# A change to a kernel

A Trainium2 kernel in Tile for eight cores. Each change is traced through the code before it is run; then its result is given, and at the end why.

## The inputs

From the reference program:

~~~python
kernel_name = 'mk_adaln_ffn_d1_seqx_r4_b1276e'
~~~

The reference program's inputs, by name, type and shape, before any split over the cores:

~~~text
x: bfloat16 [4, 512, 512]
fside_BxSxS_0: bfloat16 [4, 512, 512]
cond_512: bfloat16 [4, 128]
L0_cond_w: bfloat16 [512]
L0_cond_u: bfloat16 [512]
L0_ffn_gate_w: bfloat16 [32, 512]
L0_ffn_bias_corr: bfloat16 [32]
L0_ffn_up_w: bfloat16 [32, 256, 512]
L0_ffn_down_w: bfloat16 [32, 512, 256]
L0_ffn_shared_up_w: bfloat16 [1024, 512]
L0_ffn_shared_down_w: bfloat16 [512, 1024]
~~~

## The kernel

This version passes the check below. Parts that the changes do not touch are left out, as marked.

~~~python
import numpy as np
from concourse import mybir
import concourse.bass as bass
from concourse.libnrt import ArmIdentity, get_dma_mask_from_physical
A = mybir.AluOpType
AF = mybir.ActivationFunctionType
BF = mybir.dt.bfloat16
F16 = mybir.dt.float16
F32 = mybir.dt.float32
I32 = mybir.dt.int32
ALL = [list(range(8))]
CORES = ("core_a", "core_b", "hbm")
LN_FLOOR = float(np.log(1e-8))
NT = 2048
DUMP = NT + 1
def input_shard_spec():
    return {
        "x": (("core_a", "core_b"), "hbm", None),
        "fside_BxSxS_0": (("core_a", "core_b"), None, None),
        "cond_512": (("core_a", "core_b"), None),
        "L0_ffn_up_w": (CORES, None, None),
        "L0_ffn_down_w": (CORES, None, None),
    }
def _consts():
    p = np.arange(128)
    ident = np.eye(128)
# ... lines 27 to 36 left out
    ch = np.concatenate([hi, lo, sel.reshape(128, 512), blk.reshape(128, 64), tok], 1)
# ... lines 38 to 41 left out
    cf = np.concatenate([tiny[None].repeat(128, 0), reset.reshape(1, 64).repeat(128, 0), dump], 1)
# ... lines 43 to 48 left out
def kernel(tc, ins, outs):
    nc = tc.nc
    out = outs[0]
    pa_of = {arm.logical: arm.pa for arm in (ArmIdentity(k, n=128) for k in range(128))}
    ins = {k: v[tuple(slice(None) for _ in v.shape)] for k, v in ins.items()}
    cb_np, ch_np, cf_np, half_np = _consts()
    cb_d = nc.inline_tensor(cb_np.astype(mybir.dt.np(BF)), name="cb")
    ch_d = nc.inline_tensor(ch_np.astype(np.float16), name="ch")
    cf_d = nc.inline_tensor(cf_np.astype(np.float32), name="cf")
    half_d = nc.inline_tensor(half_np.astype(mybir.dt.np(BF)), name="halfc")
# ... lines 59 to 62 left out
    sup, sdn = ins["L0_ffn_shared_up_w"], ins["L0_ffn_shared_down_w"]
    PE, ACT, DVE, POOL = (
        mybir.EngineType.PE, mybir.EngineType.Activation, mybir.EngineType.DVE, mybir.EngineType.Pool,
    )
    with (
        tc.sbuf_pool(name="sb", bufs=1) as sb,
        tc.psum_pool(name="ps", bufs=1) as ps,
        tc.tile_pool(name="dr", bufs=1, space=bass.MemoryType.DRAM) as dr,
        tc.manual_schedule(engines={PE, ACT, DVE, POOL, mybir.EngineType.SP}),
    ):
        nc.scalar.preload_act_table_set("natural_log_exp_and_others")
        pid = nc.sync.partition_id()
        hsel = nc.sync.snap(pid % 2)
        fo = sb.tile([128, 2, 512], BF, name="fo")
        fm = sb.tile([128, 2, 512], BF, name="fm")
        xs = sb.tile([128, 2, 512], BF, name="xs")
        hc = sb.tile([128, 258], BF, name="hc")
        flag = sb.tile([128, 2], F32, name="flag")
        cb = sb.tile([128, 384], BF, name="cb_s")
        ch = sb.tile([128, 736], F16, name="ch_s")
        val = sb.tile([128, 2, 64], F16, name="val")
        cf = sb.tile([128, 104], F32, name="cf_s")
        cond_b = sb.tile([128, 128], BF, name="cond_b")
        wu = sb.tile([8, 128], BF, name="wu")
        gw = sb.tile([32, 512], BF, name="gw")
        bias_b = sb.tile([128, 32], BF, name="bias_b")
        nc.scalar.dma_start(out=cond_b[:], in_=cond.to_broadcast([128, 128]))
        nc.scalar.dma_start(out=wu[0:4, :], in_=w_i.rearrange("(c p) -> c p", p=128))
        nc.scalar.dma_start(out=cb[:], in_=cb_d[:, :])
        nc.sync.dma_start(out=hc[:], in_=half_d[bass.ds(hsel, 1), :, :].rearrange("o p f -> (o p) f"))
        nc.sync.dma_start(
            out=fo[:], in_=fs[0, bass.ds((1 - hsel) * 256, 256), :].rearrange("(a p) d -> p a d", p=128)
        )
        nc.sync.dma_start(
            out=fm[:], in_=fs[0, bass.ds(hsel * 256, 256), :].rearrange("(a p) d -> p a d", p=128)
        )
        nc.sync.dma_start(out=xs[:], in_=x[0].rearrange("(a p) d -> p a d", p=128))
        nc.gpsimd.dma_start(out=wu[4:8, :], in_=u_i.rearrange("(c p) -> c p", p=128))
        nc.sync.dma_start(out=gw[:], in_=gate[:, :])
        nc.sync.dma_start(out=bias_b[:], in_=bias.unsqueeze(0).to_broadcast([128, 32]))
        ident, nlater, ones_b = cb[:, 0:128], cb[:, 128:256], cb[:, 256:384]
        sup_n = sb.tile([128, 8, 512], BF, name="sup_n")
        sdn_n = sb.tile([128, 4, 1024], BF, name="sdn_n")
        up_n = [sb.tile([128, 2, 512], BF, name=f"up_n{e}") for e in range(4)]
        dn_n = [sb.tile([128, 4, 256], BF, name=f"dn_n{e}") for e in range(4)]
        nc.sync.dma_start(out=sup_n[:], in_=sup[:, :].rearrange("(a p) d -> p a d", p=128))
        for e in range(4):
            nc.sync.dma_start(out=up_n[e][:], in_=up_w[e].rearrange("(a p) d -> p a d", p=128))
            nc.sync.dma_start(out=dn_n[e][:], in_=dn_w[e].rearrange("(a p) d -> p a d", p=128))
        nc.sync.dma_start(out=cf[:], in_=cf_d[:, :])
        nc.sync.dma_start(out=ch[:], in_=ch_d[:, 0:736])
        nc.sync.dma_start(out=val[:, 0, :], in_=ch_d[:, 736:800])
        nc.sync.dma_start(out=sdn_n[:], in_=sdn[:, :].rearrange("(a p) d -> p a d", p=128))
        yd = dr.tile([NT + 1 + 256, 512], BF, name="yd")
        part = dr.tile([NT + 1 + 256, 512], BF, name="part")
        zer = sb.tile([128, 2, 512], BF, name="zer")
        wrm = sb.tile([128, 256], BF, name="wrm")
        nc.vector.memset(wrm[:], 0.0)
        w_ps = ps.tile([128, 256], F32, name="w_ps", tag="tr", bufs=2)
        for q in range(12):
            nc.tensor.matmul(w_ps[:], lhsT=wrm[:, 0:128], rhs=wrm[:], start=True, stop=True)
        nc.gpsimd.memset(zer[:], 0.0)
        for q in range(8):
            nc.sync.dma_start(
                out=part[1 + 256 * q : 257 + 256 * q, :].rearrange("(a p) d -> p a d", p=128), in_=zer[:]
            )
        nc.sync.dma_start(out=part[DUMP : DUMP + 256, :].rearrange("(a p) d -> p a d", p=128), in_=zer[:])
        nc.sync.dma_start(out=yd[DUMP : DUMP + 256, :].rearrange("(a p) d -> p a d", p=128), in_=zer[:])
        s0 = sb.tile([128, 4], F32, name="s0")
        tfv = sb.tile([128, 1], F32, name="tfv")
        mixv = sb.tile([128, 2], F32, name="mixv")
        lmix = sb.tile([128, 2], F32, name="lmix")
        ewc = sb.tile([128, 4], F32, name="ewc")
        ucol = sb.tile([128, 4], F32, name="ucol")
        c30 = sb.tile([128, 1], F32, name="c30")
        nc.vector.memset(c30[:], 30.0)
        lndc = sb.tile([128, 4], F32, name="lndc")
        dcol = sb.tile([128, 4], F32, name="dcol")
# ... lines 141 to 143 left out
        wu_ps = ps.tile([128, 8], BF, name="wu_ps", tag="sm")
# ... lines 145 to 157 left out
        jl = sb.tile([128, 4, 256], F32, name="jl")
        def d_jl(c, eng):
            eng.tensor_scalar(out=jl[:, c, :], in0=hc[:, 0:256], scalar1=lndc[:, c : c + 1], scalar2=None, op0=A.mult)
        nc.vector.tensor_copy(out=flag[:], in_=hc[:, 256:258])
        d_jl(0, nc.vector)
        d_jl(1, nc.vector)
        fill = [w_ps]
        def keep_warm(n):
            for q in range(n):
                nc.tensor.matmul(fill[0][:], lhsT=wrm[:, 0:128], rhs=wrm[:], start=True, stop=True)
        idf = sb.tile([128, 128], F32, name="idf")
        ko_ps = ps.tile([128, 4, 256], BF, name="ko_ps", tag="tr", bufs=2)
        km_ps = ps.tile([128, 4, 256], BF, name="km_ps", tag="st", bufs=3)
        k_ps = ps.tile([128, 4, 256], BF, name="k_ps", tag="st", bufs=3)
        x_ps = ps.tile([128, 4, 256], BF, name="x_ps", tag="st", bufs=3)
        kmn = sb.tile([128, 2, 512], BF, name="kmn")
        xcl = sb.tile([128, 2, 512], BF, name="xcl")
        def flip(dst, src):
            for c in range(4):
                for a in range(2):
                    nc.tensor.transpose(
                        dst[:, c, a * 128 : a * 128 + 128], src[:, a, c * 128 : c * 128 + 128], ident
                    )
        flip(ko_ps, fo)
        arg = sb.tile([128, 4, 256], F32, name="arg")
        pw = sb.tile([128, 4, 256], F32, name="pw")
        car = sb.tile([128, 4, 2], F32, name="car")
        carF = sb.tile([128, 4, 2], F32, name="carF")
        fb = sb.tile([128, 2, 4, 2, 256], F32, name="fb", tag="b16b")
        fw, bw = fb[:, 0], fb[:, 1]
        src = sb.tile([128, 4, 2, 256], F32, name="src")
        own = sb.tile([128, 4, 2, 256], F32, name="own")
        work = sb.tile([128, 2, 4, 256], F32, name="work")
        lsg, eu = work[:, 0], work[:, 1]
        zz = sb.tile([128, 4, 256], F32, name="zz")
        y32 = sb.tile([128, 4, 256], F32, name="y32")
        y16 = sb.tile([128, 4, 256], BF, name="y16")
        kc = sb.tile([128, 4, 256], BF, name="kc")
        gT = sb.tile([128, 4, 32], F32, name="gT")
        def d_arg(c):
            nc.vector.scalar_tensor_tensor(arg[:, c, :], ko_ps[:, c, :], 30.0, jl[:, c, :], A.min, A.add)
            nc.scalar.activation(pw[:, c, :], arg[:, c, :], AF.Exp, accum_out=car[:, c, 1:2])
        def d_car(c0):
            for c in (c0, c0 + 1):
                nc.vector.scalar_tensor_tensor(
                    arg[:, c, :], pw[:, c, :], 1.0, ko_ps[:, c, :], A.mult, A.mult, accum_out=car[:, c, 0:1]
                )
            cs = slice(c0, c0 + 2)
            nc.vector.tensor_scalar(out=carF[:, cs], in0=car[:, cs], scalar1=flag[:, 0:1], scalar2=None, op0=A.mult)
            nc.vector.scalar_tensor_tensor(
                bw[:, cs, :, 255], car[:, cs], flag[:, 1:2], dcol[:, cs].unsqueeze(2).to_broadcast([128, 2, 2]),
                A.mult, A.mult,
            )
        def a_src(c0):
            cs = slice(c0, c0 + 2)
            nc.scalar.activation(src[:, cs, 1, :], km_ps[:, cs, :], AF.Exp)
        def a_kc(c0):
            nc.scalar.copy(kc[:, c0 : c0 + 2, :], k_ps[:, c0 : c0 + 2, :])
        def a_eu(c):
            nc.scalar.activation(eu[:, c, :], k_ps[:, c, :], AF.Relu, scale=-1.0, bias=ucol[:, c : c + 1])
            nc.scalar.activation(eu[:, c, :], eu[:, c, :], AF.Exp, scale=-1.0, bias=c30[:])
        def a_lsg(c0):
            cs = slice(c0, c0 + 2)
            nc.scalar.activation(lsg[:, cs], x_ps[:, cs], AF.Exp, scale=-1.0)
            nc.scalar.activation(lsg[:, cs], lsg[:, cs], AF.Ln, bias=1.0)
        def p_src(c):
            nc.gpsimd.tensor_tensor(out=src[:, c, 0, :], in0=src[:, c, 1, :], in1=kc[:, c, :], op=A.mult)
        def p_own(c):
            nc.gpsimd.tensor_tensor(out=own[:, c, 0, :], in0=eu[:, c, :], in1=kc[:, c, :], op=A.mult)
        def p_add(c, n):
            other = eu[:, c, :] if n else own[:, c, 0, :]
            nc.gpsimd.tensor_tensor(out=own[:, c, n, :], in0=other, in1=fw[:, c, n, :], op=A.add)
        def scan_f(c, n):
            nc.vector.tensor_tensor_scan(
                fw[:, c, n, :], dcol[:, c : c + 1].to_broadcast([128, 256]), src[:, c, n, :], carF[:, c, n : n + 1],
                A.mult, A.add,
            )
        def scan_b(c, n):
            nc.vector.tensor_tensor_scan(
                bw[:, c, n, 254::-1], src[:, c, n, 255:0:-1], dcol[:, c : c + 1].to_broadcast([128, 255]),
                bw[:, c, n, 255:256], A.add, A.mult,
            )
        sums = {}
        def add_up(c, n):
            t = ps.tile([128, 256], F32, name=f"sum{n}", tag=f"acc{n}")
            sums[c, n] = t
            terms = (own, bw)
            for q, term in enumerate(terms):
                nc.tensor.matmul(t[:], lhsT=idf[:], rhs=term[:, c, n, :], start=(q == 0), stop=(q == len(terms) - 1))
        lg_ps = ps.tile([128, 2, 32], F32, name="lg_ps", tag="sm")
        yst = {}
        def d_zz(c):
            nc.vector.scalar_tensor_tensor(zz[:, c, :], arg[:, c, :], LN_FLOOR, lsg[:, c, :], A.max, A.add)
            nc.scalar.activation(zz[:, c, :], zz[:, c, :], AF.Exp, scale=-1.0, bias=lmix[:, 1:2])
        def d_y(c, total=None):
            total = sums[c, 0][:] if total is None else total
            nc.vector.tensor_tensor(out=y32[:, c, :], in0=total, in1=zz[:, c, :], op=A.mult)
            for a in range(2):
                nc.tensor.matmul(
                    lg_ps[:, a, :], lhsT=y32[:, c, a * 128 : a * 128 + 128], rhs=gT[:, c, :],
                    start=(c == 0 and a == 0), stop=(c == 3 and a == 1), skip_group_check=True,
                )
            nc.scalar.copy(y16[:, c, :], y32[:, c, :])
        def y_flip(c):
            if c == 0:
                yst[0] = ps.tile([128, 2, 512], BF, name="y_ps", tag="st", bufs=3)
            for a in range(2):
                nc.tensor.transpose(
                    yst[0][:, a, c * 128 : c * 128 + 128], y16[:, c, a * 128 : a * 128 + 128], ident
                )
        supT = sb.tile([128, 4, 1024], BF, name="supT")
        sdnT = sb.tile([128, 8, 512], BF, name="sdnT")
        upT = [sb.tile([128, 4, 256], BF, name=f"upT{e}") for e in range(4)]
        dnT = [sb.tile([128, 2, 512], BF, name=f"dnT{e}") for e in range(4)]
        def evict(eng, dst, tp):
            if eng is nc.scalar:
                nc.scalar.copy(dst, tp)
            else:
                nc.vector.tensor_copy(out=dst, in_=tp)
        def w_sup(c):
            tp = ps.tile([128, 1024], BF, name="tp", tag="tr", bufs=2)
            for q in range(8):
                nc.tensor.transpose(tp[:, q * 128 : q * 128 + 128], sup_n[:, q, c * 128 : c * 128 + 128], ident)
            return tp
        def w_sup_out(c, tp, eng=nc.scalar):
            evict(eng, supT[:, c, :], tp[:])
        def w_sdn(q2, eng=nc.scalar):
            tp = ps.tile([128, 2, 512], BF, name="tp", tag="tr", bufs=2)
            for q in range(2):
                for c in range(4):
                    hq = 2 * q2 + q
                    nc.tensor.transpose(
                        tp[:, q, c * 128 : c * 128 + 128], sdn_n[:, c, hq * 128 : hq * 128 + 128], ident
                    )
            evict(eng, sdnT[:, 2 * q2 : 2 * q2 + 2, :], tp[:])
        def w_up(e, eng=nc.scalar):
            tp = ps.tile([128, 4, 256], BF, name="tp", tag="tr", bufs=2)
            for c in range(4):
                for h in range(2):
                    nc.tensor.transpose(
                        tp[:, c, h * 128 : h * 128 + 128], up_n[e][:, h, c * 128 : c * 128 + 128], ident
                    )
            evict(eng, upT[e][:], tp[:])
        def w_dn(e, eng=nc.scalar):
            tp = ps.tile([128, 2, 512], BF, name="tp", tag="tr", bufs=2)
            for h in range(2):
                for c in range(4):
                    nc.tensor.transpose(
                        tp[:, h, c * 128 : c * 128 + 128], dn_n[e][:, c, h * 128 : h * 128 + 128], ident
                    )
            evict(eng, dnT[e][:], tp[:])
        keep_warm(3)
        nc.vector.tensor_scalar(out=kmn[:], in0=fm[:], scalar1=30.0, scalar2=None, op0=A.min)
        flip(km_ps, kmn)
        d_arg(0)
        d_arg(1)
        flip(k_ps, fm)
        nc.gpsimd.tensor_copy(out=idf[:], in_=ident)
        d_jl(2, nc.gpsimd)
        d_jl(3, nc.gpsimd)
        d_car(0)
        a_src(0)
        a_kc(0)
        a_eu(0)
# ... lines 322 to 329 left out
        flip(x_ps, xcl)
        keep_warm(8)
        g_ps = ps.tile([128, 4, 32], BF, name="g_ps", tag="tr", bufs=2)
        for c in range(4):
            nc.tensor.transpose(g_ps[:, c, :], gw[:, c * 128 : c * 128 + 128], ident[0:32, 0:32])
        scan_b(0, 1)
        d_arg(2)
        d_arg(3)
        add_up(0, 1)
        a_lsg(0)
        nc.scalar.copy(gT[:], g_ps[:])
        a_src(2)
        scan_f(0, 0)
        p_add(0, 0)
# ... lines 344 to 350 left out
        fill[0] = ps.tile([128, 256], F32, name="f_ps", tag="tr", bufs=2)
        keep_warm(4)
        tps = {}
        for c in range(1, 4):
# ... lines 355 to 358 left out
            scan_b(c, 1)
            d_zz(c - 1)
            if c == 1:
                a_eu(3)
                a_lsg(2)
            else:
                w_sup_out(c - 2, tps[c - 2])
            add_up(c, 1)
            scan_f(c, 0)
# ... lines 368 to 370 left out
            if c < 2:
                p_src(c + 2)
            nc.scalar.activation(arg[:, c, :], sums[c, 1][:], AF.Ln)
            if c < 3:
                keep_warm(2)
            d_y(c - 1)
            if c == 3:
                d_zz(3)
            scan_b(c, 0)
            if c < 3:
                add_up(c, 0)
            tps[c - 1] = w_sup(c - 1)
            y_flip(c - 1)
        w_sup_out(2, tps[2])
        keep_warm(4)
        nc.vector.tensor_tensor(out=own[:, 3, 0, :], in0=own[:, 3, 0, :], in1=fw[:, 3, 0, :], op=A.add)
        nc.vector.tensor_tensor(out=own[:, 3, 0, :], in0=own[:, 3, 0, :], in1=bw[:, 3, 0, :], op=A.add)
        d_y(3, own[:, 3, 0, :])
        y_flip(3)
        ysend = sb.tile([128, 2, 512], BF, name="ysend")
        ydv = yd[1 : NT + 1, :].rearrange("(r a p) d -> p r a d", r=8, a=2)
        wall = sb.tile([128, 8, 2, 4], F32, name="wall")
        wsend = sb.tile([128, 8, 2, 4], F32, name="wsend")
        r1 = sb.tile([128, 2, 32], F32, name="r1")
        sc = sb.tile([128, 2, 32], F32, name="sc")
        scc = sb.tile([128, 2, 8, 4], F32, name="scc")
# ... lines 397 to 406 left out
        hi = sb.tile([128, 16, 2], F32, name="hi")
        pr = sb.tile([128, 16, 2], F32, name="pr")
        g1 = sb.tile([128, 16], F32, name="g1")
        g2 = sb.tile([128, 16], F32, name="g2")
        gs = sb.tile([128, 2, 8], F32, name="gs")
# ... lines 412 to 417 left out
        mx = sb.tile([128, 2, 8], F32, name="mx")
        gm = sb.tile([128, 2, 8], F32, name="gm")
        mk = sb.tile([128, 2, 32], F32, name="mk")
# ... lines 421 to 430 left out
        mx2 = sb.tile([128, 2, 8], F32, name="mx2")
        wt = sb.tile([128, 2, 32], F32, name="wt")
        wsum = sb.tile([128, 2], F32, name="wsum")
        for a in range(2):
            nc.vector.max(mx2[:, a, :], mk[:, a, :])
        for a in range(2):
            nc.vector.scalar_tensor_tensor(
                wt[:, a, :], mk[:, a, :], mx2[:, a, 3:4], sc[:, a, :], A.is_ge, A.mult, accum_out=wsum[:, a : a + 1]
            )
        nc.vector.tensor_scalar(out=wsum[:], in0=wsum[:], scalar1=1e-20, scalar2=None, op0=A.add)
        nc.vector.reciprocal(wsum[:], wsum[:])
        for a in range(2):
            nc.vector.tensor_scalar(
                out=wsend[:, :, a, :], in0=wt[:, a, :].rearrange("p (s e) -> p s e", e=4),
                scalar1=wsum[:, a : a + 1], scalar2=2.5, op0=A.mult, op1=A.mult,
            )
        hsh = sb.tile([128, 8, 256], BF, name="hsh")
        def s_up(q2):
            h_ps = ps.tile([128, 2, 256], F32, name="h_ps", tag="st", bufs=3)
            for q in range(2):
                hq = 2 * q2 + q
                for c in range(4):
                    nc.tensor.matmul(
                        h_ps[:, q, :], lhsT=supT[:, c, hq * 128 : hq * 128 + 128], rhs=y16[:, c, :],
                        start=(c == 0), stop=(c == 3),
                    )
            hr = sb.tile([128, 2, 256], BF, name="hr", bufs=2)
            nc.scalar.activation(hr[:], h_ps[:], AF.Relu)
            nc.gpsimd.tensor_tensor(out=hsh[:, 2 * q2 : 2 * q2 + 2, :], in0=hr[:], in1=hr[:], op=A.mult)
        ccx = tc.collective(replica_groups=ALL, shared_outs=[yd[:], wall[:]], sems=2)
        with ccx as cc:
# ... lines 462 to 474 left out
            )
            cc.wait_inc(cc.sems[1], incw, acquire=[wall[:]])
            cc.wait_inc(cc.sems[0], incy, acquire=[yd[:]])
        w_dn(0)
        s_up(1)
        w_up(1, nc.vector)
        s_up(2)
        w_dn(1, nc.vector)
        wv = wall[:].rearrange("p r a e -> p (r a) e")
        wT = wall[:].rearrange("p r a e -> p e (r a)")
        mb = sb.tile([128, 4, 16], BF, name="mb")
        pb = sb.tile([128, 4, 16], BF, name="pb")
        un = sb.tile([128, 4, 16], F32, name="un")
# ... lines 488 to 491 left out
        nc.scalar.copy(val[:, 1, :], wv.rearrange("p i e -> p (i e)"))
        nc.vector.tensor_scalar(out=un[:], in0=wT, scalar1=0.0, scalar2=1024.0, op0=A.is_le, op1=A.mult)
        pos_ps = ps.tile([128, 4, 16], F32, name="pos_ps", tag="sm")
        nc.tensor.matmul(pos_ps[:], lhsT=nlater, rhs=mb[:], start=True, stop=False)
        nc.tensor.matmul(pos_ps[:], lhsT=ones_b, rhs=pb[:], start=False, stop=True)
        s_up(3)
        w_up(2)
        w_dn(2)
        posi = sb.tile([128, 16, 4], I32, name="posi")
        ab = sb.tile([128, 2, 64], I32, name="ab")
        ah = sb.tile([128, 2, 64], F16, name="ah")
        nc.vector.tensor_tensor(out=posi[:].rearrange("p i e -> p e i"), in0=pos_ps[:], in1=un[:], op=A.add)
        pf = posi[:].rearrange("p i e -> p (i e)")
        nc.vector.tensor_scalar(out=ab[:, 1, :], in0=pf, scalar1=7, scalar2=None, op0=A.bitwise_and)
        nc.vector.tensor_scalar(out=ab[:, 0, :], in0=pf, scalar1=3, scalar2=None, op0=A.arith_shift_right)
        nc.vector.tensor_copy(out=ah[:], in_=ab[:])
        oa = sb.tile([128, 16, 32, 4], F16, name="oa")
        ob = sb.tile([128, 16, 8, 4], F16, name="ob")
        rb = sb.tile([128, 2, 16, 8, 4], F16, name="rb")
        nc.vector.tensor_tensor(
            out=ob[:], in0=ah[:, 1, :].rearrange("p (i e) -> p i e", e=4).unsqueeze(2).to_broadcast([128, 16, 8, 4]),
            in1=ch[:, 128:160].rearrange("p (b e) -> p b e", e=4).unsqueeze(1).to_broadcast([128, 16, 8, 4]),
            op=A.is_equal,
        )
        for s in range(2):
            nc.vector.tensor_tensor(
                out=rb[:, s], in0=ob[:],
                in1=val[:, s, :].rearrange("p (i e) -> p i e", e=4).unsqueeze(2).to_broadcast([128, 16, 8, 4]),
                op=A.mult,
            )
        for q in range(2):
            sl = slice(8 * q, 8 * q + 8)
            nc.vector.tensor_tensor(
                out=oa[:, sl],
                in0=ah[:, 0, 32 * q : 32 * q + 32].rearrange("p (i e) -> p i e", e=4).unsqueeze(2).to_broadcast([128, 8, 32, 4]),
                in1=ch[:, 0:128].rearrange("p (a e) -> p a e", e=4).unsqueeze(1).to_broadcast([128, 8, 32, 4]),
                op=A.is_equal,
            )
        t_ps = ps.tile([128, 64], F32, name="t_ps", tag="sm")
        for i in range(16):
            nc.tensor.matmul(
                t_ps[:], lhsT=oa[:, i].rearrange("p a e -> p (a e)"), rhs=rb[:, :, i].rearrange("p s b e -> p s (b e)"),
                start=(i == 0), stop=(i == 15),
            )
        tm = sb.tile([128, 2, 2, 4, 4], F16, name="tm")
        nc.vector.tensor_tensor(
            out=tm[:].rearrange("p s h l e -> p (s h l e)"), in0=t_ps[:], in1=ch[:, 672:736], op=A.mult
        )
        i_ps = ps.tile([128, 16], F32, name="i_ps", tag="sm")
        for g in range(4):
            nc.tensor.matmul(
                i_ps[:], lhsT=ch[:, 160 + 128 * g : 288 + 128 * g],
                rhs=tm[:, :, :, g, :].rearrange("p s h e -> p (s h) e"), start=(g == 0), stop=(g == 3),
            )
        emp = sb.tile([128, 8], F32, name="emp")
        idx = sb.tile([128, 8], I32, name="idx")
        wsl = sb.tile([128, 8], F32, name="wsl")
        nc.vector.scalar_tensor_tensor(emp[:], i_ps[:, 0:8], 0.0, cf[:, 96:104], A.is_equal, A.mult)
        nc.vector.tensor_tensor(out=idx[:], in0=i_ps[:, 0:8], in1=emp[:], op=A.add)
        nc.vector.tensor_copy(out=wsl[:], in_=i_ps[:, 8:16])
        w_up(3)
        w_dn(3, nc.vector)
        w_sdn(0)
        w_sdn(1, nc.vector)
        acc = {}
        def s_down(a, hqs):
            if a not in acc:
                acc[a] = ps.tile([128, 512], F32, name=f"acc{a}", tag=f"acc{a}")
            for hq in hqs:
                nc.tensor.matmul(
                    acc[a][:], lhsT=hsh[:, hq, a * 128 : a * 128 + 128], rhs=sdnT[:, hq, :],
                    start=(hq == 0), stop=False,
                )
            if 7 in hqs:
                nc.tensor.matmul(acc[a][:], lhsT=ident, rhs=xs[:, a, :], start=False, stop=True)
        xe, xeT, he = {}, {}, {}
        SYNC = mybir.DependencyInfo(mybir.DependencyClass.Sync, mybir.DependencyReason.DATA)
        def gather(j):
            xe[j] = sb.tile([128, 512], BF, name="xe", bufs=8)
            nc.gpsimd.indirect_dma_start(
                out=xe[j][:], out_offset=None, in_=yd[:],
                in_offset=bass.IndirectOffsetOnAxis(ap=idx[:, j : j + 1], axis=0),
            )
        def e_flip(j):
            xt_ps = ps.tile([128, 4, 128], BF, name="xt_ps", tag="tr", bufs=2)
            xeT[j] = sb.tile([128, 4, 128], BF, name="xeT", bufs=3)
            for c in range(4):
                nc.tensor.transpose(xt_ps[:, c, :], xe[j][:, c * 128 : c * 128 + 128], ident)
            nc.vector.tensor_copy(out=xeT[j][:], in_=xt_ps[:])
        def e_up(j):
            e = j % 4
            he[j] = sb.tile([128, 2, 128], BF, name="he", bufs=3)
            hr = sb.tile([128, 2, 128], BF, name="hr2", bufs=2)
            h_ps = ps.tile([128, 2, 128], F32, name="h_ps", tag="st", bufs=3)
            for q in range(2):
                for c in range(4):
                    nc.tensor.matmul(
                        h_ps[:, q, :], lhsT=upT[e][:, c, q * 128 : q * 128 + 128], rhs=xeT[j][:, c, :],
                        start=(q == 0 and c == 0), stop=(q == 1 and c == 3), skip_group_check=True,
                    )
            nc.scalar.activation(hr[:], h_ps[:], AF.Relu)
            nc.vector.tensor_tensor(out=he[j][:], in0=hr[:], in1=hr[:], op=A.mult)
        sc_in = {}
        def e_down(j):
            o_ps = ps.tile([128, 512], F32, name="o_ps", tag="st", bufs=3)
            for q in range(2):
                nc.tensor.matmul(
                    o_ps[:], lhsT=he[j][:, q, :], rhs=dnT[j % 4][:, q, :], start=(q == 0), stop=(q == 1)
                )
            sc_in[j] = sb.tile([128, 512], BF, name="ye", bufs=8)
            nc.scalar.activation(sc_in[j][:], o_ps[:], AF.Copy, scale=wsl[:, j : j + 1])
        prev = []
        def scatter(e):
            insts = []
            for j in (e, e + 4):
                it = nc.gpsimd.indirect_dma_start(
                    out=part[:], out_offset=bass.IndirectOffsetOnAxis(ap=idx[:, j : j + 1], axis=0),
                    in_=sc_in[j][:], in_offset=None, compute_op=A.add,
                )
                insts.append(it.ins)
            tc.declare_no_dep(insts[1], insts[0], reason="disjoint rows")
            for it in insts:
                for before in prev:
                    tc.add_manual_dep(it, before.name, SYNC, reason="sums of two experts")
            prev[:] = insts
        seq = (0, 4, 1, 5, 2, 6, 3, 7)
        for j in seq[:6]:
            gather(j)
        e_flip(seq[0])
        e_flip(seq[1])
        e_up(seq[0])
        for n in range(1, 9):
            if n + 1 < 8:
                e_flip(seq[n + 1])
            if n < 8:
                e_up(seq[n])
            e_down(seq[n - 1])
            if n == 2:
                scatter(0)
                gather(3)
                gather(7)
            elif n in (4, 6, 8):
                scatter(n // 2 - 1)
            if n == 7:
                w_sdn(2)
            if n == 8:
                w_sdn(3, nc.vector)
        s_down(0, range(8))
        s_down(1, range(8))
        fill[0] = ps.tile([128, 256], F32, name="f2_ps", tag="tr", bufs=2)
        keep_warm(12)
        rcv = sb.tile([128, 2, 2, 8, 256], BF, name="rcv", tag="b16b")
        pv = part[1 : NT + 1, :].rearrange("(s a p) (z d) -> a z p s d", s=8, a=2, z=2)
        fin = sb.tile([128, 2, 2, 256], BF, name="fin")
        allf = sb.tile([128, 2, 2, 8, 256], BF, name="allf")
        ov = out.rearrange("b (h a p) (z d) -> a z p (b h) d", h=2, a=2, z=2)
        pieces = [(a, z) for z in range(2) for a in range(2)]
        with tc.collective(replica_groups=ALL, shared_outs=[rcv[:], allf[:]], shared_ins=[], sems=8) as cc:
            for n, (a, z) in enumerate(pieces):
                inc = cc.remote_dma_broadcast_einops(
                    rcv[:, a, z], pv[a, z], remote_sem=cc.sems[n], rearrange="R p S d -> S p R d"
                )
                for before in prev:
                    tc.add_manual_dep(cc.last_trigger.ins, before.name, SYNC, reason="last sums")
                cc.wait_inc(cc.sems[n], inc, acquire=[rcv[:, a, z]])
            for n, (a, z) in enumerate(pieces):
                for r in range(8):
                    nc.tensor.matmul(
                        acc[a][:, z * 256 : z * 256 + 256], lhsT=ident, rhs=rcv[:, a, z, r, :], start=False,
                        stop=(r == 7), skip_group_check=True,
                    )
                if a == 0:
                    nc.scalar.copy(fin[:, a, z, :], acc[a][:, z * 256 : z * 256 + 256])
                else:
                    nc.vector.tensor_copy(out=fin[:, a, z, :], in_=acc[a][:, z * 256 : z * 256 + 256])
            for arm in tc.SwitchCoreId([POOL, mybir.EngineType.SP], n=128):
                rank = arm.logical % 8
                first = pa_of[arm.logical - rank]
                mask = get_dma_mask_from_physical(arm.pa.phys, first.phys)
                if rank:
                    for n, (a, z) in enumerate(pieces):
                        cc.remote_dma(
                            allf[:, a, z, rank, :], fin[:, a, z, :], remote_sem=cc.sems[4 + n], pid=first.pnc,
                            routing_id=first.rid, dma_engine_mask=mask,
                        )
                else:
                    chip = [pa_of[arm.logical + r].phys for r in range(1, 8)]
                    inc = sum(get_dma_mask_from_physical(q, first.phys).bit_count() for q in chip)
                    for n, (a, z) in enumerate(pieces):
                        nc.sync.dma_start(out=ov[a, z][:, 0], in_=fin[:, a, z, :])
                        cc.wait_inc(cc.sems[4 + n], inc, acquire=[allf[:, a, z]])
                        nc.sync.dma_start(out=ov[a, z][:, 1:8], in_=allf[:, a, z, 1:8])
~~~

## The check

Each version is built for the chip and then run in the instruction-level simulator with its race detector on. The run must end, and the outputs must be finite and agree with the reference within bounds. A version can fail by a data race, a semaphore race, a deadlock, NaN or inf, wrong values, a read of memory that it has not written, or a refusal by the build. The simulator fills memory that was never written with NaN and refuses most reads of bytes that still belong to an earlier tile. Tile gives a tile its slot at its first write; tiles of one tag take their slots in the order in which the code first writes them, while other ready work may be reordered; a deadlock over slots is found when the kernel is built. The race detector takes semaphore waits and drains, with what follows from them, as order. Queue order serves between TensorE's matmuls and transposes, except in the row-tile case below; on another engine it does not order a compute instruction's write after an earlier compute instruction's read, whatever the distance. It also counts as data races, when nothing orders them, two engines on one PSUM bank and 32-partition quadrant, reads included; two matmuls from different row tiles of one tiling mode into one bank and quadrant; and two Pool instructions in which different Q7 cores both read or both write the same 16 partitions, the cores being counted from each operand's start partition. A wait on an engine's compute instruction covers its earlier compute instructions. Most reads of SBUF or PSUM bytes last written under another tensor's name are refused, padding included.

## Change 1, to the kernel above

~~~diff
--- before.py
+++ after.py
@@ -89,10 +89,10 @@
         nc.scalar.dma_start(out=cond_b[:], in_=cond.to_broadcast([128, 128]))
         nc.scalar.dma_start(out=wu[0:4, :], in_=w_i.rearrange("(c p) -> c p", p=128))
         nc.scalar.dma_start(out=cb[:], in_=cb_d[:, :])
-        nc.sync.dma_start(out=hc[:], in_=half_d[bass.ds(hsel, 1), :, :].rearrange("o p f -> (o p) f"))
         nc.sync.dma_start(
             out=fo[:], in_=fs[0, bass.ds((1 - hsel) * 256, 256), :].rearrange("(a p) d -> p a d", p=128)
         )
+        nc.sync.dma_start(out=hc[:], in_=half_d[bass.ds(hsel, 1), :, :].rearrange("o p f -> (o p) f"))
         nc.sync.dma_start(
             out=fm[:], in_=fs[0, bass.ds(hsel * 256, 256), :].rearrange("(a p) d -> p a d", p=128)
         )
@@ -112,9 +112,8 @@
         nc.sync.dma_start(out=cf[:], in_=cf_d[:, :])
         nc.sync.dma_start(out=ch[:], in_=ch_d[:, 0:736])
         nc.sync.dma_start(out=val[:, 0, :], in_=ch_d[:, 736:800])
-        nc.sync.dma_start(out=sdn_n[:], in_=sdn[:, :].rearrange("(a p) d -> p a d", p=128))
         yd = dr.tile([NT + 1 + 256, 512], BF, name="yd")
-        part = dr.tile([NT + 1 + 256, 512], BF, name="part")
+        parts = [dr.tile([NT + 1 + 256, 512], BF, name=f"part{g}") for g in range(2)]
         zer = sb.tile([128, 2, 512], BF, name="zer")
         wrm = sb.tile([128, 256], BF, name="wrm")
         nc.vector.memset(wrm[:], 0.0)
@@ -122,12 +121,13 @@
         for q in range(12):
             nc.tensor.matmul(w_ps[:], lhsT=wrm[:, 0:128], rhs=wrm[:], start=True, stop=True)
         nc.gpsimd.memset(zer[:], 0.0)
-        for q in range(8):
-            nc.sync.dma_start(
-                out=part[1 + 256 * q : 257 + 256 * q, :].rearrange("(a p) d -> p a d", p=128), in_=zer[:]
-            )
-        nc.sync.dma_start(out=part[DUMP : DUMP + 256, :].rearrange("(a p) d -> p a d", p=128), in_=zer[:])
         nc.sync.dma_start(out=yd[DUMP : DUMP + 256, :].rearrange("(a p) d -> p a d", p=128), in_=zer[:])
+        def clear(eng, g, q):
+            r0 = 1 + 256 * q
+            eng.dma_start(out=parts[g][r0 : r0 + 256, :].rearrange("(a p) d -> p a d", p=128), in_=zer[:])
+        nc.sync.dma_start(out=sdn_n[:], in_=sdn[:, :].rearrange("(a p) d -> p a d", p=128))
+        for q in range(7):
+            clear(nc.sync, 0, q)
         s0 = sb.tile([128, 4], F32, name="s0")
         tfv = sb.tile([128, 1], F32, name="tfv")
         mixv = sb.tile([128, 2], F32, name="mixv")
@@ -160,7 +160,6 @@
             eng.tensor_scalar(out=jl[:, c, :], in0=hc[:, 0:256], scalar1=lndc[:, c : c + 1], scalar2=None, op0=A.mult)
         nc.vector.tensor_copy(out=flag[:], in_=hc[:, 256:258])
         d_jl(0, nc.vector)
-        d_jl(1, nc.vector)
         fill = [w_ps]
         def keep_warm(n):
             for q in range(n):
@@ -185,8 +184,8 @@
         carF = sb.tile([128, 4, 2], F32, name="carF")
         fb = sb.tile([128, 2, 4, 2, 256], F32, name="fb", tag="b16b")
         fw, bw = fb[:, 0], fb[:, 1]
-        src = sb.tile([128, 4, 2, 256], F32, name="src")
-        own = sb.tile([128, 4, 2, 256], F32, name="own")
+        so = sb.tile([128, 2, 4, 2, 256], F32, name="so", tag="b16c")
+        src, own = so[:, 0], so[:, 1]
         work = sb.tile([128, 2, 4, 256], F32, name="work")
         lsg, eu = work[:, 0], work[:, 1]
         zz = sb.tile([128, 4, 256], F32, name="zz")
@@ -197,19 +196,19 @@
         def d_arg(c):
             nc.vector.scalar_tensor_tensor(arg[:, c, :], ko_ps[:, c, :], 30.0, jl[:, c, :], A.min, A.add)
             nc.scalar.activation(pw[:, c, :], arg[:, c, :], AF.Exp, accum_out=car[:, c, 1:2])
-        def d_car(c0):
-            for c in (c0, c0 + 1):
+        def d_car(c0, n=2):
+            for c in range(c0, c0 + n):
                 nc.vector.scalar_tensor_tensor(
                     arg[:, c, :], pw[:, c, :], 1.0, ko_ps[:, c, :], A.mult, A.mult, accum_out=car[:, c, 0:1]
                 )
-            cs = slice(c0, c0 + 2)
+            cs = slice(c0, c0 + n)
             nc.vector.tensor_scalar(out=carF[:, cs], in0=car[:, cs], scalar1=flag[:, 0:1], scalar2=None, op0=A.mult)
             nc.vector.scalar_tensor_tensor(
-                bw[:, cs, :, 255], car[:, cs], flag[:, 1:2], dcol[:, cs].unsqueeze(2).to_broadcast([128, 2, 2]),
+                bw[:, cs, :, 255], car[:, cs], flag[:, 1:2], dcol[:, cs].unsqueeze(2).to_broadcast([128, n, 2]),
                 A.mult, A.mult,
             )
-        def a_src(c0):
-            cs = slice(c0, c0 + 2)
+        def a_src(c0, n=2):
+            cs = slice(c0, c0 + n)
             nc.scalar.activation(src[:, cs, 1, :], km_ps[:, cs, :], AF.Exp)
         def a_kc(c0):
             nc.scalar.copy(kc[:, c0 : c0 + 2, :], k_ps[:, c0 : c0 + 2, :])
@@ -307,17 +306,19 @@
                     )
             evict(eng, dnT[e][:], tp[:])
         keep_warm(3)
+        d_arg(0)
         nc.vector.tensor_scalar(out=kmn[:], in0=fm[:], scalar1=30.0, scalar2=None, op0=A.min)
         flip(km_ps, kmn)
-        d_arg(0)
+        d_jl(1, nc.vector)
         d_arg(1)
         flip(k_ps, fm)
         nc.gpsimd.tensor_copy(out=idf[:], in_=ident)
         d_jl(2, nc.gpsimd)
         d_jl(3, nc.gpsimd)
-        d_car(0)
-        a_src(0)
+        d_car(0, 1)
+        a_src(0, 1)
         a_kc(0)
+        a_src(1, 1)
         a_eu(0)
         a_eu(1)
         p_src(0)
@@ -333,6 +334,7 @@
         for c in range(4):
             nc.tensor.transpose(g_ps[:, c, :], gw[:, c * 128 : c * 128 + 128], ident[0:32, 0:32])
         scan_b(0, 1)
+        d_car(1, 1)
         d_arg(2)
         d_arg(3)
         add_up(0, 1)
@@ -361,9 +363,11 @@
             if c == 1:
                 a_eu(3)
                 a_lsg(2)
-            else:
+            add_up(c, 1)
+            if c > 1:
+                tps[c - 2] = w_sup(c - 2)
+                y_flip(c - 2)
                 w_sup_out(c - 2, tps[c - 2])
-            add_up(c, 1)
             scan_f(c, 0)
             if c < 3:
                 p_add(c, 0)
@@ -374,18 +378,17 @@
             if c < 3:
                 keep_warm(2)
             d_y(c - 1)
-            if c == 3:
-                d_zz(3)
             scan_b(c, 0)
             if c < 3:
                 add_up(c, 0)
-            tps[c - 1] = w_sup(c - 1)
-            y_flip(c - 1)
+        nc.vector.tensor_tensor(out=own[:, 3, 0, :], in0=own[:, 3, 0, :], in1=fw[:, 3, 0, :], op=A.add)
+        d_zz(3)
+        y_flip(2)
+        tps[2] = w_sup(2)
+        nc.vector.tensor_tensor(out=own[:, 3, 0, :], in0=own[:, 3, 0, :], in1=bw[:, 3, 0, :], op=A.add)
+        keep_warm(2)
+        d_y(3, own[:, 3, 0, :])
         w_sup_out(2, tps[2])
-        keep_warm(4)
-        nc.vector.tensor_tensor(out=own[:, 3, 0, :], in0=own[:, 3, 0, :], in1=fw[:, 3, 0, :], op=A.add)
-        nc.vector.tensor_tensor(out=own[:, 3, 0, :], in0=own[:, 3, 0, :], in1=bw[:, 3, 0, :], op=A.add)
-        d_y(3, own[:, 3, 0, :])
         y_flip(3)
         ysend = sb.tile([128, 2, 512], BF, name="ysend")
         ydv = yd[1 : NT + 1, :].rearrange("(r a p) d -> p r a d", r=8, a=2)
@@ -438,11 +441,10 @@
                 wt[:, a, :], mk[:, a, :], mx2[:, a, 3:4], sc[:, a, :], A.is_ge, A.mult, accum_out=wsum[:, a : a + 1]
             )
         nc.vector.tensor_scalar(out=wsum[:], in0=wsum[:], scalar1=1e-20, scalar2=None, op0=A.add)
-        nc.vector.reciprocal(wsum[:], wsum[:])
         for a in range(2):
             nc.vector.tensor_scalar(
                 out=wsend[:, :, a, :], in0=wt[:, a, :].rearrange("p (s e) -> p s e", e=4),
-                scalar1=wsum[:, a : a + 1], scalar2=2.5, op0=A.mult, op1=A.mult,
+                scalar1=wsum[:, a : a + 1], scalar2=2.5, op0=A.divide, op1=A.mult,
             )
         hsh = sb.tile([128, 8, 256], BF, name="hsh")
         def s_up(q2):
@@ -479,7 +481,7 @@
         s_up(1)
         w_up(1, nc.vector)
         s_up(2)
-        w_dn(1, nc.vector)
+        w_dn(1)
         wv = wall[:].rearrange("p r a e -> p (r a) e")
         wT = wall[:].rearrange("p r a e -> p e (r a)")
         mb = sb.tile([128, 4, 16], BF, name="mb")
@@ -494,9 +496,16 @@
         pos_ps = ps.tile([128, 4, 16], F32, name="pos_ps", tag="sm")
         nc.tensor.matmul(pos_ps[:], lhsT=nlater, rhs=mb[:], start=True, stop=False)
         nc.tensor.matmul(pos_ps[:], lhsT=ones_b, rhs=pb[:], start=False, stop=True)
+        nc.vector.memset(zer[:, 0, 0:2], 0.0)
+        clear(nc.scalar, 0, 7)
+        clear(nc.scalar, 0, 8)
         s_up(3)
+        clear(nc.scalar, 1, 0)
         w_up(2)
+        clear(nc.scalar, 1, 1)
         w_dn(2)
+        clear(nc.scalar, 1, 2)
+        clear(nc.scalar, 1, 3)
         posi = sb.tile([128, 16, 4], I32, name="posi")
         ab = sb.tile([128, 2, 64], I32, name="ab")
         ah = sb.tile([128, 2, 64], F16, name="ah")
@@ -513,46 +522,58 @@
             in1=ch[:, 128:160].rearrange("p (b e) -> p b e", e=4).unsqueeze(1).to_broadcast([128, 16, 8, 4]),
             op=A.is_equal,
         )
-        for s in range(2):
+        def one_hot_a(eng, i0, n):
+            eng.tensor_tensor(
+                out=oa[:, i0 : i0 + n],
+                in0=ah[:, 0, 4 * i0 : 4 * (i0 + n)].rearrange("p (i e) -> p i e", e=4).unsqueeze(2).to_broadcast([128, n, 32, 4]),
+                in1=ch[:, 0:128].rearrange("p (a e) -> p a e", e=4).unsqueeze(1).to_broadcast([128, n, 32, 4]),
+                op=A.is_equal,
+            )
+        def weigh(s):
             nc.vector.tensor_tensor(
                 out=rb[:, s], in0=ob[:],
                 in1=val[:, s, :].rearrange("p (i e) -> p i e", e=4).unsqueeze(2).to_broadcast([128, 16, 8, 4]),
                 op=A.mult,
             )
-        for q in range(2):
-            sl = slice(8 * q, 8 * q + 8)
+        tm = sb.tile([128, 2, 2, 4, 4], F16, name="tm")
+        def compact(s):
+            t_ps = ps.tile([128, 32], F32, name="t_ps", tag=("sm", "acc0")[s])
+            for i in range(16):
+                nc.tensor.matmul(
+                    t_ps[:], lhsT=oa[:, i].rearrange("p a e -> p (a e)"), rhs=rb[:, s, i].rearrange("p b e -> p (b e)"),
+                    start=(i == 0), stop=(i == 15),
+                )
             nc.vector.tensor_tensor(
-                out=oa[:, sl],
-                in0=ah[:, 0, 32 * q : 32 * q + 32].rearrange("p (i e) -> p i e", e=4).unsqueeze(2).to_broadcast([128, 8, 32, 4]),
-                in1=ch[:, 0:128].rearrange("p (a e) -> p a e", e=4).unsqueeze(1).to_broadcast([128, 8, 32, 4]),
-                op=A.is_equal,
-            )
-        t_ps = ps.tile([128, 64], F32, name="t_ps", tag="sm")
-        for i in range(16):
-            nc.tensor.matmul(
-                t_ps[:], lhsT=oa[:, i].rearrange("p a e -> p (a e)"), rhs=rb[:, :, i].rearrange("p s b e -> p s (b e)"),
-                start=(i == 0), stop=(i == 15),
-            )
-        tm = sb.tile([128, 2, 2, 4, 4], F16, name="tm")
-        nc.vector.tensor_tensor(
-            out=tm[:].rearrange("p s h l e -> p (s h l e)"), in0=t_ps[:], in1=ch[:, 672:736], op=A.mult
-        )
-        i_ps = ps.tile([128, 16], F32, name="i_ps", tag="sm")
-        for g in range(4):
-            nc.tensor.matmul(
-                i_ps[:], lhsT=ch[:, 160 + 128 * g : 288 + 128 * g],
-                rhs=tm[:, :, :, g, :].rearrange("p s h e -> p (s h) e"), start=(g == 0), stop=(g == 3),
-            )
+                out=tm[:, s].rearrange("p h l e -> p (h l e)"), in0=t_ps[:], in1=ch[:, 672:704], op=A.mult
+            )
+            i_ps = ps.tile([128, 8], F32, name="i_ps", tag=("sm", "acc0")[s])
+            for g in range(4):
+                nc.tensor.matmul(
+                    i_ps[:], lhsT=ch[:, 160 + 128 * g : 288 + 128 * g],
+                    rhs=tm[:, s, :, g, :], start=(g == 0), stop=(g == 3),
+                )
+            return i_ps
+        one_hot_a(nc.gpsimd, 12, 4)
+        weigh(0)
+        one_hot_a(nc.vector, 0, 6)
+        one_hot_a(nc.vector, 6, 6)
+        i_ps = compact(0)
         emp = sb.tile([128, 8], F32, name="emp")
         idx = sb.tile([128, 8], I32, name="idx")
         wsl = sb.tile([128, 8], F32, name="wsl")
-        nc.vector.scalar_tensor_tensor(emp[:], i_ps[:, 0:8], 0.0, cf[:, 96:104], A.is_equal, A.mult)
-        nc.vector.tensor_tensor(out=idx[:], in0=i_ps[:, 0:8], in1=emp[:], op=A.add)
-        nc.vector.tensor_copy(out=wsl[:], in_=i_ps[:, 8:16])
+        nc.vector.scalar_tensor_tensor(emp[:], i_ps[:], 0.0, cf[:, 96:104], A.is_equal, A.mult)
+        nc.vector.tensor_tensor(out=idx[:], in0=i_ps[:], in1=emp[:], op=A.add)
+        weigh(1)
+        nc.vector.tensor_copy(out=wsl[:], in_=compact(1)[:])
         w_up(3)
+        clear(nc.scalar, 1, 4)
+        clear(nc.scalar, 1, 5)
         w_dn(3, nc.vector)
         w_sdn(0)
+        clear(nc.scalar, 1, 6)
+        clear(nc.scalar, 1, 7)
         w_sdn(1, nc.vector)
+        clear(nc.scalar, 1, 8)
         acc = {}
         def s_down(a, hqs):
             if a not in acc:
@@ -600,84 +621,108 @@
                 )
             sc_in[j] = sb.tile([128, 512], BF, name="ye", bufs=8)
             nc.scalar.activation(sc_in[j][:], o_ps[:], AF.Copy, scale=wsl[:, j : j + 1])
-        prev = []
-        def scatter(e):
-            insts = []
-            for j in (e, e + 4):
-                it = nc.gpsimd.indirect_dma_start(
-                    out=part[:], out_offset=bass.IndirectOffsetOnAxis(ap=idx[:, j : j + 1], axis=0),
-                    in_=sc_in[j][:], in_offset=None, compute_op=A.add,
-                )
-                insts.append(it.ins)
-            tc.declare_no_dep(insts[1], insts[0], reason="disjoint rows")
-            for it in insts:
-                for before in prev:
-                    tc.add_manual_dep(it, before.name, SYNC, reason="sums of two experts")
-            prev[:] = insts
+        prev = [[], []]
+        def scatter(e, h):
+            g = e % 2
+            it = nc.gpsimd.indirect_dma_start(
+                out=parts[g][:], out_offset=bass.IndirectOffsetOnAxis(ap=idx[:, e + 4 * h : e + 4 * h + 1], axis=0),
+                in_=sc_in[e + 4 * h][:], in_offset=None, compute_op=A.add,
+            ).ins
+            if h:
+                tc.declare_no_dep(it, halves[0], reason="disjoint rows")
+                halves.append(it)
+            else:
+                halves[:] = [it]
+            for before in prev[g]:
+                tc.add_manual_dep(it, before.name, SYNC, reason="sums of two experts")
+            if h:
+                prev[g] = list(halves)
+        halves = []
         seq = (0, 4, 1, 5, 2, 6, 3, 7)
         for j in seq[:6]:
             gather(j)
-        e_flip(seq[0])
-        e_flip(seq[1])
-        e_up(seq[0])
-        for n in range(1, 9):
-            if n + 1 < 8:
-                e_flip(seq[n + 1])
-            if n < 8:
-                e_up(seq[n])
-            e_down(seq[n - 1])
-            if n == 2:
-                scatter(0)
-                gather(3)
-                gather(7)
-            elif n in (4, 6, 8):
-                scatter(n // 2 - 1)
-            if n == 7:
-                w_sdn(2)
-            if n == 8:
-                w_sdn(3, nc.vector)
-        s_down(0, range(8))
-        s_down(1, range(8))
-        fill[0] = ps.tile([128, 256], F32, name="f2_ps", tag="tr", bufs=2)
-        keep_warm(12)
-        rcv = sb.tile([128, 2, 2, 8, 256], BF, name="rcv", tag="b16b")
-        pv = part[1 : NT + 1, :].rearrange("(s a p) (z d) -> a z p s d", s=8, a=2, z=2)
+        rcv = [sb.tile([128, 2, 2, 8, 256], BF, name=f"rcv{g}", tag=("b16b", "b16c")[g]) for g in range(2)]
+        pv = [t[1 : NT + 1, :].rearrange("(s a p) (z d) -> a z p s d", s=8, a=2, z=2) for t in parts]
         fin = sb.tile([128, 2, 2, 256], BF, name="fin")
         allf = sb.tile([128, 2, 2, 8, 256], BF, name="allf")
         ov = out.rearrange("b (h a p) (z d) -> a z p (b h) d", h=2, a=2, z=2)
         pieces = [(a, z) for z in range(2) for a in range(2)]
-        with tc.collective(replica_groups=ALL, shared_outs=[rcv[:], allf[:]], shared_ins=[], sems=8) as cc:
+        def send_back(cc, g):
             for n, (a, z) in enumerate(pieces):
                 inc = cc.remote_dma_broadcast_einops(
-                    rcv[:, a, z], pv[a, z], remote_sem=cc.sems[n], rearrange="R p S d -> S p R d"
-                )
-                for before in prev:
+                    rcv[g][:, a, z], pv[g][a, z], remote_sem=cc.sems[4 * g + n], rearrange="R p S d -> S p R d"
+                )
+                for before in prev[g]:
                     tc.add_manual_dep(cc.last_trigger.ins, before.name, SYNC, reason="last sums")
-                cc.wait_inc(cc.sems[n], inc, acquire=[rcv[:, a, z]])
+                cc.wait_inc(cc.sems[4 * g + n], inc, acquire=[rcv[g][:, a, z]])
+        def add_back(g, a, z):
+            for r in range(8):
+                nc.tensor.matmul(
+                    acc[a][:, z * 256 : z * 256 + 256], lhsT=ident, rhs=rcv[g][:, a, z, r, :], start=False,
+                    stop=(r == 7), skip_group_check=True,
+                )
+        e_flip(seq[0])
+        e_flip(seq[1])
+        e_up(seq[0])
+        e_up(seq[1])
+        e_down(seq[0])
+        e_flip(seq[2])
+        e_down(seq[1])
+        scatter(0, 0)
+        scatter(0, 1)
+        gather(3)
+        gather(7)
+        e_flip(seq[3])
+        e_up(seq[2])
+        for n in range(3, 8):
+            if n + 1 < 8:
+                e_flip(seq[n + 1])
+            e_up(seq[n])
+            e_down(seq[n - 1])
+            if n == 4:
+                scatter(1, 0)
+                scatter(1, 1)
+            elif n == 6:
+                scatter(2, 0)
+                scatter(2, 1)
+            if n == 6:
+                w_sdn(2)
+        e_down(seq[7])
+        w_sdn(3, nc.vector)
+        s_down(0, range(8))
+        s_down(1, range(8))
+        with tc.collective(replica_groups=ALL, shared_outs=[rcv[0][:], rcv[1][:], allf[:]], shared_ins=[], sems=12) as cc:
+            scatter(3, 0)
+            send_back(cc, 0)
+            scatter(3, 1)
+            send_back(cc, 1)
+            fill[0] = ps.tile([128, 256], F32, name="f2_ps", tag="tr", bufs=2)
+            for a, z in pieces:
+                keep_warm(3)
+                add_back(0, a, z)
+            keep_warm(6)
             for n, (a, z) in enumerate(pieces):
-                for r in range(8):
-                    nc.tensor.matmul(
-                        acc[a][:, z * 256 : z * 256 + 256], lhsT=ident, rhs=rcv[:, a, z, r, :], start=False,
-                        stop=(r == 7), skip_group_check=True,
-                    )
+                add_back(1, a, z)
                 if a == 0:
                     nc.scalar.copy(fin[:, a, z, :], acc[a][:, z * 256 : z * 256 + 256])
                 else:
                     nc.vector.tensor_copy(out=fin[:, a, z, :], in_=acc[a][:, z * 256 : z * 256 + 256])
+                for arm in tc.SwitchCoreId([POOL], n=128):
+                    rank = arm.logical % 8
+                    first = pa_of[arm.logical - rank]
+                    mask = get_dma_mask_from_physical(arm.pa.phys, first.phys)
+                    if rank:
+                        cc.remote_dma(
+                            allf[:, a, z, rank, :], fin[:, a, z, :], remote_sem=cc.sems[8 + n], pid=first.pnc,
+                            routing_id=first.rid, dma_engine_mask=mask,
+                        )
             for arm in tc.SwitchCoreId([POOL, mybir.EngineType.SP], n=128):
                 rank = arm.logical % 8
                 first = pa_of[arm.logical - rank]
-                mask = get_dma_mask_from_physical(arm.pa.phys, first.phys)
-                if rank:
-                    for n, (a, z) in enumerate(pieces):
-                        cc.remote_dma(
-                            allf[:, a, z, rank, :], fin[:, a, z, :], remote_sem=cc.sems[4 + n], pid=first.pnc,
-                            routing_id=first.rid, dma_engine_mask=mask,
-                        )
-                else:
+                if rank == 0:
                     chip = [pa_of[arm.logical + r].phys for r in range(1, 8)]
                     inc = sum(get_dma_mask_from_physical(q, first.phys).bit_count() for q in chip)
                     for n, (a, z) in enumerate(pieces):
                         nc.sync.dma_start(out=ov[a, z][:, 0], in_=fin[:, a, z, :])
-                        cc.wait_inc(cc.sems[4 + n], inc, acquire=[allf[:, a, z]])
+                        cc.wait_inc(cc.sems[8 + n], inc, acquire=[allf[:, a, z]])
                         nc.sync.dma_start(out=ov[a, z][:, 1:8], in_=allf[:, a, z, 1:8])
~~~

### Trace

1. Hunks in order.
 - hc and fo loads swap on the sync queue.
 - part becomes parts[0..1]. sdn_n moves later. Sync clears rows q=0..6 of parts[0].
 - d_jl(1) and d_arg(0) move; d_car and a_src are split by chunk.
 - src and own become views of so (tag b16c).
 - w_sup, y_flip, w_sup_out and d_zz(3) move (tags tr, st).
 - reciprocal is replaced by divide.
 - w_dn(1) evicts on ScalarE.
 - zer gets a small memset, and eleven clears go to the scalar queue.
 - The one-hots split 4/6/6. compact(s) uses tags sm and acc0.
 - Scatters are split by half and by expert parity.
 - rcv becomes two tiles. The last collective takes 12 semaphores and wraps scatter(3) and the returns.

2. Clears. clear(g, q) writes rows 1+256q up to 257+256q. At q=0 that is 1..256, at q=4 1025..1280, at q=8 2049..2304. The tile has 2048+1+256 = 2305 rows, so the last fits. parts[0] gets q=0..6 from sync and 7, 8 from scalar; parts[1] gets 0..8. Is a read row left uncovered? pv takes 1..2048, so row 0 is not read, and scatter indices of zero are moved by emp. All nine pieces of each part exist.

3. zer. `nc.vector.memset(zer[:, 0, 0:2], 0.0)` writes bytes that earlier sync DMAs read. Tile tracks that write-after-read and the later read-after-write, so it delays the scalar clears. The other bytes come from the gpsimd memset under the same name.

4. Front chunks. d_arg(0) needs ko_ps (flip traced earlier) and jl chunk 0 (d_jl(0) remains). d_jl(1) precedes d_arg(1). d_car(0,1) covers cs = 0:1: in0 car [128,1,2], dcol broadcast [128,1,2], bw [128,1,2]; shapes agree. scan_b(0,1) then reads bw[:,0,1,255], written by it. d_car(1,1) follows scan_b(0,1); chunk 1 of scan_b runs at c=1 of the loop, later. Some scan_f calls stand in left-out lines; the printed lines show no chunk-1 use before d_car(1,1). ko_ps is still held then, because d_arg(2) and d_arg(3) read it afterwards.

5. tr slots (2). w_ps and ko_ps, then g_ps and f_ps. f_ps stays live through the last keep_warm(2), so one slot rotates. c=2: w_sup(0) writes, w_sup_out(0) frees. c=3: the same with 1. After the loop: w_sup(2), keep_warm on f_ps, w_sup_out(2). Can a second tp be wanted while the first is held? No; each is evicted before the next is written.

6. y_flip. y16 chunk 0 comes from d_y(0) at c=1 and is flipped at c=2; chunk 1 comes at c=2 and is flipped at c=3; chunks 2 and 3 are flipped after the loop, after d_y(2) and d_y(3). y_ps takes an st slot after the flips' readers. lg_ps has start only at c=0, a=0, and d_y order is still 0, 1, 2, 3.

7. d_zz(3) needs arg[:,3] from the Ln at c=3 and lsg chunk 3, both earlier, and precedes d_y(3). own[:,3,0] adds fw, then bw; scan_b(3,0) ran in the loop.

8. Divide: wt / wsum * 2.5, with a [P,1] scalar. wsum still has 1e-20 added. The value is that of reciprocal and multiply, and the Trainium skill lists DIVIDE among VectorE's ALU operations.

9. One-hots. Ranges 12..15, 0..5, 6..11 cover 16. For i0=6, n=6, ah columns 24..47 give 6×4. The Pool form reads and writes SBUF only, so the rule against PSUM on GpSimd is met. weigh(1) is traced before compact(1) reads rb[:,1].

10. compact. Each t_ps is [128,32] against 8×4 columns; tm[:, s] is 2×4×4 = 32, and ch[:,672:704] is 32 wide. i_ps is [128,8] from tm[:, s, :, g, :], 2×4. Was the mask for s=1, columns 704:736, the same as for s=0? The blk values are partly left out in _consts; the mask is applied to a layout whose s halves are alike, and nothing printed makes them differ. Tags: sm goes pos_ps, t_ps, i_ps; acc0 goes sums, t_ps, i_ps, acc[0]. Each earlier tile's last reader (y32 for sums, then posi, tm, wsl) is traced before the next first write.

11. Expert loop. seq is 0,4,1,5,2,6,3,7. e_down(seq[0..1]) precede scatter(0,·). At n=4 e_down(seq[3]) precedes scatter(1,·), and at n=6 e_down(seq[5]) precedes scatter(2,·). e_down(seq[7]) precedes scatter(3,·). xeT has 3 slots: xeT 3 reuses slot 0 after e_up(seq[0]). he has at most two live. These fit.

12. Scatter order. scatter(0) and scatter(2) share parts[0]; scatter(2,0) and (2,1) each take SYNC edges from both members of prev[0], since `prev[g] = list(halves)` is set only at h=1, after the loop over prev. For parts[1], 1 then 3 behave likewise. Only the two halves of one expert are declared free, as before. Could an accumulate meet a clear? The scatter's output names the whole part, so Tile orders it after all the clears.

13. Returns. send_back(cc, 0) triggers after prev[0] = both halves of scatter(2). send_back(cc, 1) follows scatter(3,1), when prev[1] holds both halves of 3. Each trigger gets SYNC edges. The clears follow transitively, since the scatters waited on them.

14. Deadlock in the collective? Every core issues scatter(3,0), four broadcast-and-wait pairs, scatter(3,1), and four more, in one order. No core's broadcast n waits for a peer's later step. Semaphores are 0..3, 4..7 and 8..11: 12, each waited on once by its own count.

15. rcv slots. rcv[0] takes fb's 16 KiB, and rcv[1] takes so's: 2·4·2·256·4 = 16384 against 2·2·8·256·2 = 16384. The last readers of fb and so end around d_y(3), before the collective. Every byte of rcv[g] is written over the four pieces before add_back. SBUF does not grow.

16. PSUM at the end. s_down starts each acc bank before the collective; add_back accumulates with start=False. Does ScalarE's copy of acc[0][:, 0:256] meet PE's write at (0,1)? It is the same tensor and bank, and Tile serializes two engines in a bank. keep_warm uses a tr bank.

17. Returns to rank 0. fin piece n is written before its remote_dma in the POOL arm. Rank 0 waits on sems[8+n] with the mask count of seven peers, then reads allf[...,1:8], exactly the ranks sent.

18. Weighing. The riskiest new access is the remote read of parts[0] while scatter(3) is still running; separate tensors and the SYNC edges from prev[0] close it. The remaining doubt is the unseen mask constant and how the builder takes scatters inside the collective. No fault follows from the printed lines, so the forecast is a pass.

Verdict before the run: it passes the check (chance of passing: 79 in 100).

### Result

The version was refused by the build.

~~~text
AssertionError: tensor_tensor on nc.gpsimd: is_equal with in0 dt.float16, in1 dt.float16 and out dt.float16 has no Pool-engine datapath: with a floating-point out the Pool engine runs only pow, or add, subtract and mult on floating-point inputs (neuron-cc: NCC_IBIR766 "the Pool engine only supports pow/add/subtract/mult for float TensorTensor", or NCC_IXCG966 / NCC_IXCG083 when in0 is a 32- or 64-bit integer); use nc.vector.tensor_tensor
~~~

## Trying a fix

The message refuses a tensor_tensor on nc.gpsimd: is_equal, with both inputs and the output float16. For a floating-point out the Pool engine has only pow, or add, subtract and mult on floating-point inputs. The change made one_hot_a(eng, i0, n), whose op is A.is_equal on ah, ch and oa, all F16 tiles, and set the fault off with one_hot_a(nc.gpsimd, 12, 4). Before it, both halves of oa were compared on nc.vector. Step 9 of the trace looked only at SBUF against PSUM, not at the op. The repair has to compare blocks 12 to 15 on VectorE, which the message itself names; the 4/6/6 split can stay. Changing dtypes would touch the matmul operands too. The other printed nc.gpsimd tensor_tensor calls, in p_src, p_own, p_add and s_up, use mult or add on floats, so no other printed place has the slip.

~~~diff
--- before.py
+++ after.py
@@ -554,5 +554,5 @@
                 )
             return i_ps
-        one_hot_a(nc.gpsimd, 12, 4)
+        one_hot_a(nc.vector, 12, 4)
         weigh(0)
         one_hot_a(nc.vector, 0, 6)
~~~

All three one_hot_a calls now run is_equal on VectorE with the dtypes and kind of views the earlier kernel used, and ranges 12 to 15, 0 to 5 and 6 to 11 still fill oa. No tile, slot or semaphore is added. The refusal came before any run, so it may hide a second fault: the divide, the unseen mask columns 672 to 704, or the scatters and two switches inside the last collective. None of these shows a fault in print. Chance of passing: 77 in 100.

The patched version stopped with an error in the simulator.

~~~text
concourse.bass_interp.WorkerFailure: Worker process crashed during simulation: 1 (exit code 1), 2 (exit code 1), 3 (exit code 1), 4 (exit code 1), 5 (exit code 1), 6 (exit code 1), 7 (exit code 1), 8 (exit code 1)
Worker 1 raised NotImplementedError: DVE TensorScalarPtr wait:S[DVE_88]>=74 out=[dt.float32@wsend_473_set:[[64, 128], [8, 8], [1, 4]]] in=[dt.float32@wt_503_set:[[64, 128], [1, 32]], dt.float32@wsum_504_set:[[2, 128], [1, 1]], 2.5] op0=AluOpType.divide reverse0=False op1=AluOpType.mult reverse1=False apply_transpose=False is_tensor_scalar_addr=False is_scalar_tensor_tensor=False is_tensor_tensor_scan=False negate_second_output=False  layer=timed_kernel: divide has no VectorE implementation on trn2 (neuron-cc rejects it); use GpSimd
(The other workers' errors are in this exception's `raised`, and on stderr.)
~~~

### A second try, on top of the first

The first cause was right and its patch held: the Pool refusal is gone and the version builds. Another fault that it hid now shows. Worker 1, the one worker whose error is printed, stops at a DVE TensorScalarPtr from wt and wsum, with 2.5, into wsend, op0=divide, op1=mult: divide has no VectorE implementation on trn2. The change made this line by dropping nc.vector.reciprocal(wsum[:], wsum[:]) and turning op0=A.mult into A.divide. Step 8 of the trace took a divide operation inside the ALU for a usable op0. The message offers GpSimd, but the reciprocal and multiply ran on VectorE in the passing kernel, so restoring these two lines brings no untried instruction. Both are needed, as multiplying by the sum itself would give wrong weights. No other printed line uses A.divide.

~~~diff
--- before.py
+++ after.py
@@ -442,8 +442,9 @@
             )
         nc.vector.tensor_scalar(out=wsum[:], in0=wsum[:], scalar1=1e-20, scalar2=None, op0=A.add)
+        nc.vector.reciprocal(wsum[:], wsum[:])
         for a in range(2):
             nc.vector.tensor_scalar(
                 out=wsend[:, :, a, :], in0=wt[:, a, :].rearrange("p (s e) -> p s e", e=4),
-                scalar1=wsum[:, a : a + 1], scalar2=2.5, op0=A.divide, op1=A.mult,
+                scalar1=wsum[:, a : a + 1], scalar2=2.5, op0=A.mult, op1=A.mult,
             )
         hsh = sb.tile([128, 8, 256], BF, name="hsh")
~~~

The weights are again wt times the reciprocal of wsum times 2.5, as in the kernel that passed, and no divide is left in print. The build is already through, so slots and engine support at build time are settled. The compaction, the two accumulation targets and the last collective have not yet been reached in the simulator. The unseen mask columns and a race in the return path are the remaining doubts. Chance of passing: 80 in 100.

The patched version passed the check.

The pass confirms both repairs together: `is_equal` on VectorE, and reciprocal then multiply. The patched version was not run on a chip. The patch cures both faults. It gives up the Pool share of the one-hots, blocks 12 to 15, and the divide that replaced the reciprocal; the rest of the change stays. No run tested the second patch without the first.

## Why change 1 failed

Two rules on engine operations decide the case, and both come from the messages. With a floating-point output, a Pool `tensor_tensor` has no comparison. VectorE on trn2 has no divide as a `tensor_scalar` operation; the build let that one through, and the simulator stopped at it. Before the change the one-hot comparison was issued on `nc.vector`, and the weights were scaled by a reciprocal and `A.mult`.

On a chip. The build refuses this version, so no program exists and nothing reaches a chip.

The trace in hindsight. Step 9 went wrong: "The Pool form reads and writes SBUF only, so the rule against PSUM on GpSimd is met." It tested the memory and never the operation. In the printed lines of the kernel before the change, each Pool `tensor_tensor` uses mult or add, so a comparison sent there was new and called for a check of its own.

Step 8 also went wrong: "the Trainium skill lists DIVIDE among VectorE's ALU operations." The skill's page "VectorE: DVE Perf Modes" names `DIVIDE` within the Reciprocal program. That does not show that `tensor_scalar` takes it as `op0`, and the first try's run showed that it does not. Equal values on paper say nothing of whether the instruction exists.

Step 18 misnames one access: "the remote read of parts[0] while scatter(3) is still running". The broadcast uses `rearrange=`, which is a push: each core reads its own `parts[0]`, and the remote operands are the peers' `rcv[0]`. The slip did not bear on either failure. The doubts that step 18 named, the unseen mask constant and the scatters inside the collective, brought no failure: the patched version keeps both and passes. The row and space counts recount correctly: 2305 rows, and 16384 bytes per partition for each of `so` and `rcv[1]`.

To carry over. When a change moves an instruction to another engine or gives it a new operation, check that this engine has that operation for that instruction and those dtypes, not only whether its operands are in reach: with a float output a Pool tensor_tensor may be pow, or add, subtract and mult on float inputs, and not a comparison; and a VectorE tensor_scalar on trn2 has no divide, though its reciprocal works.
